# A change to a kernel

A Trainium2 kernel in raw Bass for eight cores. Each change is traced through the code before it is run; then its result is given, and at the end why.

## The inputs

From the reference program:

~~~python
kernel_name = 'mk_adj_preln_d2_adj_r2_20bb8a'
~~~

The reference program's inputs, by name, type and shape, before any split over the cores:

~~~text
x: float32 [8, 1024, 128]
adj: float32 [1024, 1024]
L0_gnn_Ws: float32 [3, 128, 128]
L0_gnn_bias: float32 [128]
L1_gnn_weight_1: float32 [128, 128, 7]
~~~

## The kernel

This version passes the check below. Parts that the changes do not touch are left out, as marked.

~~~python
from contextlib import ExitStack
import concourse.bass as bass
from concourse import mybir
F32 = mybir.dt.float32
F16 = mybir.dt.float16
BF16 = mybir.dt.bfloat16
I32 = mybir.dt.int32
ALU = mybir.AluOpType
ACT = mybir.ActivationFunctionType
AX = mybir.AxisListType
CORES = 8
P = 128
EXPONENT = 0x7F800000
ONE_ULP = 1 << 23
BIAS = 127
LEAST_DEGREE = 2.0 ** -45
PART_LOG = 14
PART = 2.0 ** PART_LOG
H_SCALE = 2.0 ** 11
ROW_ROOT = 32.5
EPS = 1e-5
SCALE_FIELD = 189
BATCHES = ((0, 1), (2,), (3,), (4,), (5,), (6,), (7,), (8,))
def build(nc, x, adj_t, w0, bias, w1, out):
    _, M, F = x.shape
    N = M * P
    HALF = N // 2
    Q = M // 2
    with ExitStack() as ctx:
        def sb(name, shape, dt=F32):
            return ctx.enter_context(nc.sbuf_tensor(name, shape, dt))
        def sem(name):
            return ctx.enter_context(nc.semaphore(name))
        A32 = sb("A32", [P, M, M, P])
        ATh = sb("ATh", [P, M, M, P], F16)
        ATl = sb("ATl", [P, M, M, P], F16)
        AZh = sb("AZh", [P, M, P], F16)
        AZl = sb("AZl", [P, M, P], F16)
        x_in = sb("x_in", [P, M, F])
        xb = sb("xb", [P, M, F])
        xn = sb("xn", [P, M, F])
        x2 = sb("x2", [P, M, F])
        R0 = sb("R0", [P, M, F])
        G = sb("G", [P, M, F])
        HW = sb("HW", [P, M, 2, F])
        HV = sb("HV", [P, M, 4, F])
        XV = sb("XV", [P, M, F])
        R = sb("R", [P, M, F])
# ... lines 49 to 54 left out
        wcat = [sb("w0_in", [P, 3, F]), sb("w1_in", [P, 7, F])]
        NB = [3, 4]
# ... lines 57 to 70 left out
        gmax = sb("gmax", [P, M + 1])
        gmax_bf = gmax[:, :].bitcast(BF16).rearrange("p (m h) -> p m h", h=2)
        gpow, scale, back = (sb(n, [P, M + 1]) for n in "gpow scale back".split())
        root_in, root, positive, rinv0, rinv, d0, d1, d2, dp, dinv, drho, dr2 = (
            sb(n, [P, M]) for n in "root_in root positive rinv0 rinv d0 d1 d2 dp dinv drho dr2".split())
        zw0, zrow1, alpha0, alpha1, ev2, ev3, ev4 = (
            sb(n, [P, M]) for n in "zw0 zrow1 alpha0 alpha1 ev2 ev3 ev4".split())
        squares = sb("squares", [P, 5])
# ... lines 79 to 82 left out
        wscale1, wback1, k0, c1k, dk = (
            sb(n, [P, 1]) for n in "wscale1 wback1 k0 c1k dk".split())
        c0, c0inv, c1, c1inv, c2, c2inv, c3, c3inv, c4, c4inv, grow, growp, growi, q2, q2p, q2i = (
            sb(n, [P, 1]) for n in
            "c0 c0inv c1 c1inv c2 c2inv c3 c3inv c4 c4inv grow growp growi q2 q2p q2i".split())
        def bank(name):
            return ctx.enter_context(nc.psum_tensor(name, [P, 512], F32))
        psY = [bank("psY0"), bank("psY1")]
        psT = [bank("psT0"), bank("psT1")]
        psW = [bank(f"psW{i}") for i in range(4)]
        Y_BANKS = (psY[0], psY[1], psW[0], psW[1], psW[2], psW[3], psT[0], psT[1])
        HW_BANKS = Y_BANKS[Q:]
        deg_ps = psY[0][:, 0:M]
        total_ps = psY[1][:, 0:M + 1]
        f_ps = psY[1][:, M + 1:M + 2]
        x_landed = [sem(f"x_landed{a}") for a in range(2)]
        adj_landed = [sem(f"adj_landed{k}") for k in range(M)]
        (w0_landed, w1_landed, bias_landed, out_landed, consts, ident_made, dve_step, w0_ready, w1_ready,
         gram, gram_max, total, scaled, at_hi, at_lo, at_lo_last, zd_hi, zd_lo,
         ln_var, ln_sd, ln_shift, xn_act, xn_pool, xn_dve, xT_done, hT_hi, hT_lo,
         w_hi, w_lo, w1_scaled, g_done, hw_done, hw_copied, g_copied, degrees, root_in_ready, root_ready, f_col, f_sum, z_scale,
         b_squares, b_roots, b_cols, b_row_ps, b_row, b_bc_ps, b_bound_read,
         z_hi, z_lo, y_done, r_made, r0_done, xb_done, x2_done, hv_ps, hv_copied, xv_made,
         result_made) = (sem(n) for n in """w0_landed w1_landed bias_landed out_landed consts ident_made dve_step w0_ready
         w1_ready gram gram_max total scaled at_hi at_lo at_lo_last zd_hi zd_lo
         ln_var ln_sd ln_shift xn_act xn_pool xn_dve xT_done hT_hi hT_lo
         w_hi w_lo w1_scaled g_done hw_done hw_copied g_copied degrees root_in_ready root_ready f_col f_sum z_scale
         b_squares b_roots b_cols b_row_ps b_row b_bc_ps b_bound_read
         z_hi z_lo y_done r_made r0_done xb_done x2_done hv_ps hv_copied xv_made result_made""".split())
        def half(a):
            return slice(a * HALF, (a + 1) * HALF)
        def node_tile(t):
            return slice(t * P, (t + 1) * P)
        def tiles(a):
            return range(a * Q, (a + 1) * Q)
        def in_bank(t):
            return slice((t % Q) * F, (t % Q + 1) * F)
        def g_tile(t):
            return psW[t // Q][:, in_bank(t)]
        def y_tile(p, t):
            if p == 2:
                return Y_BANKS[Q + t // 2][:, t % 2 * F:(t % 2 + 1) * F]
            return Y_BANKS[t][:, 0:F]
        def slot(r):
            return r + 1
        def batch_of(r):
            return [i for i, b in enumerate(BATCHES) if slot(r) in b][0]
        def y_count(p, t):
            return p * M + t + 1
        def z_ready(p, k):
            return p * M + k + 1
        def r_count(p, t):
            return {0: 0, 2: M, 3: 2 * M}[p] + t + 1
        def upper_half(ap):
            return ap.bitcast(BF16).rearrange("p (i h) -> p i h", h=2)[:, :, 1]
        block = ctx.enter_context(nc.Block())
        @block.sync
        def _(sp):
            def load_block(r):
                sp.dma_start(A32[:, r, :, :].rearrange("p k i -> p (k i)"), adj_t[r]).then_inc(adj_landed[r], 16)
            sp.dma_start(x_in[:, 0:Q, :], x[:, 0:Q, :]).then_inc(x_landed[0], 16)
            sp.dma_start(wcat[0][:, :, :], w0).then_inc(w0_landed, 16)
            sp.dma_start(x_in[:, Q:M, :], x[:, Q:M, :]).then_inc(x_landed[1], 16)
            for r in range(M):
                load_block(r)
            sp.dma_start(wcat[1][:, :, :], w1).then_inc(w1_landed, 16)
            sp.dma_start(bias_b[:, :], bias.partition_broadcast(P)).then_inc(bias_landed, 16)
            for t in range(M):
                sp.wait_ge(result_made, t + 1)
                sp.dma_start(out[t], result[:, t, :]).then_inc(out_landed, 16)
            sp.wait_ge(out_landed, 16 * M)
        @block.gpsimd
        def _(pool):
            nc.gpsimd.memset(ident[:, :], 0.0).then_inc(ident_made, 1)
            pool.wait_ge(ident_made, 1)
            nc.gpsimd.affine_select(out=ident[:, :], in_=ident[:, :], compare_op=ALU.not_equal, fill=1.0, base=0,
                                    pattern=[[-1, P]], channel_multiplier=1).then_inc(ident_made, 1)
            def zero_diagonal(out_ap, in_ap, done):
                nc.gpsimd.affine_select(out=out_ap, in_=in_ap, compare_op=ALU.not_equal, fill=0.0, base=0,
                                        pattern=[[-1, P]], channel_multiplier=1).then_inc(done, 1)
            def zero_hi(r):
                pool.wait_ge(at_hi, r + 1)
                zero_diagonal(AZh[:, r, :], ATh[:, r, r, :], zd_hi)
            def zero_lo(r):
                if r == M - 1:
                    pool.wait_ge(at_lo_last, 1)
                else:
                    pool.wait_ge(at_lo, r + 1)
                zero_diagonal(AZl[:, r, :], ATl[:, r, r, :], zd_lo)
            pool.wait_ge(w0_landed, 16)
            nc.gpsimd.tensor_tensor(wcat[0][:, 1, :], wcat[0][:, 1, :], wcat[0][:, 0, :], ALU.subtract).then_inc(w0_ready, 1)
            pool.wait_ge(w0_ready, 1)
            nc.gpsimd.tensor_scalar(wcat[0][:, 0, :], wcat[0][:, 0, :], 2.0, 1.0, ALU.mult, ALU.mult).then_inc(w0_ready, 1)
            pool.wait_ge(ln_shift, 1)
            for t in tiles(1):
                nc.gpsimd.tensor_scalar(xn[:, t, :], x_in[:, t, :], rstd[:, t:t + 1], shift[:, t:t + 1],
                                        ALU.mult, ALU.add).then_inc(xn_pool, 1)
            for r in range(M):
                zero_hi(r)
                zero_lo(r)
            pool.wait_ge(z_scale, 1)
            pool.wait_ge(w1_landed, 16)
            nc.gpsimd.tensor_tensor(wcat[1][:, 0:3, :], wcat[1][:, 0:3, :], wcat[1][:, 4:7, :], ALU.add).then_inc(w1_ready, 1)
            pool.wait_ge(bias_landed, 16)
            for a in range(2):
                pool.wait_ge(x_landed[a], 16)
                nc.gpsimd.tensor_tensor(xb[:, a * Q:(a + 1) * Q, :], x_in[:, a * Q:(a + 1) * Q, :],
                                        bias_b[:, :].unsqueeze(1).broadcast_to([P, Q, F]), ALU.add).then_inc(xb_done, 1)
            for a in range(2):
                pool.wait_ge(hw_copied, 2 * (a + 1))
# ... lines 193 to 195 left out
            for a in range(2):
                pool.wait_ge(ln_shift, 2 + a)
                t = tiles(a)[3]
                nc.gpsimd.tensor_scalar(xn[:, t, :], x2[:, t, :], rstd[:, t:t + 1], shift[:, t:t + 1],
                                        ALU.mult, ALU.add).then_inc(xn_pool, 1)
            for t in range(M):
                pool.wait_ge(x2_done, t + 1)
# ... lines 203 to 205 left out
        def _(act):
            def deviation(call, s):
                act.wait_ge(ln_var, call + 1)
                nc.scalar.activation(sd[:, s], var[:, s], ACT.Sqrt).then_inc(ln_sd, 1)
            def normalise(call, src, ts):
                act.wait_ge(ln_shift, call + 1)
                for t in ts:
                    nc.scalar.activation(xn[:, t, :], src[:, t, :], ACT.Identity, scale=rstd[:, t:t + 1],
                                         bias=shift[:, t:t + 1]).then_inc(xn_act, 1)
            def adjacency_hi(r):
                act.wait_ge(adj_landed[r], 16)
                act.wait_ge(scaled, batch_of(r) + 1)
                nc.scalar.activation(ATh[:, r, :, :], A32[:, r, :, :], ACT.Copy,
                                     scale=scale[:, slot(r):slot(r) + 1]).then_inc(at_hi, 1)
            def transposed(call, ps):
                act.wait_ge(xT_done, call + 1)
                nc.scalar.activation(hT[:, half(call)], ps[:, :], ACT.Relu, scale=1 / H_SCALE).then_inc(hT_hi, 1)
            def transposed_hi(call, ps):
                act.wait_ge(xT_done, call + 1)
                nc.scalar.activation(hTh[:, half(call % 2)], ps[:, :], ACT.Relu).then_inc(hT_hi, 1)
            def weights_hi():
                act.wait_ge(w1_scaled, 1)
                act.wait_ge(w1_ready, 1)
                nc.scalar.activation(Wh[:, :], wcat[1][:, 0:NB[1], :].rearrange("p k o -> p (k o)"), ACT.Copy,
                                     scale=wscale1[:, :]).then_inc(w_hi, 1)
            def split_hi(p, k, src, s):
                nc.scalar.activation(Zh[p % 2][:, k, :], src, ACT.Copy, scale=s).then_inc(z_hi, 1)
            def hw_to_sbuf(i):
                act.wait_ge(hw_done, i + 1)
                ps = HW_BANKS[i][:, :].rearrange("p (t w f) -> p t w f", t=2, w=2)
                nc.scalar.activation(HW[:, 2 * i:2 * i + 2, :, :], ps, ACT.Copy).then_inc(hw_copied, 1)
            def hv_to_sbuf(t):
                act.wait_ge(hv_ps, t + 1)
                nc.scalar.activation(HV[:, t, :, :].rearrange("p v f -> p (v f)"), psY[t % 2][:, :], ACT.Copy,
                                     scale=wback1[:, :]).then_inc(hv_copied, 1)
            act.wait_ge(consts, 5)
            nc.scalar.activation(first_root[:, :], seed[:, :], ACT.Sqrt)
            act.wait_ge(ident_made, 2)
            nc.scalar.activation(ident_bf[:, :], ident[:, :], ACT.Copy).then_inc(ident_made, 1)
            deviation(0, slice(0, M))
            normalise(0, x_in, tiles(0))
            adjacency_hi(0)
            transposed(0, psW[2])
            adjacency_hi(1)
            transposed(1, psW[3])
            for r in range(2, M):
                adjacency_hi(r)
            for a in range(2):
                act.wait_ge(g_done, (a + 1) * Q)
                nc.scalar.activation(G[:, a * Q:(a + 1) * Q, :].rearrange("p t f -> p (t f)"), psW[a][:, :],
                                     ACT.Copy).then_inc(g_copied, 1)
            act.wait_ge(root_in_ready, 1)
            nc.scalar.activation(root[:, :], root_in[:, :], ACT.Sqrt).then_inc(root_ready, 1)
            act.wait_ge(z_scale, 1)
            for k in range(M):
                act.wait_ge(g_copied, k // Q + 1)
                split_hi(0, k, G[:, k, :], zw0[:, k:k + 1])
            for i in range(Q):
                hw_to_sbuf(i)
            act.wait_ge(b_squares, 1)
            nc.scalar.activation(bcols[:, :], squares[:, :], ACT.Sqrt).then_inc(b_roots, 1)
            act.wait_ge(z_scale, 2)
            for t in range(M):
# ... lines 269 to 271 left out
            deviation(1, slice(0, Q))
            normalise(1, x2, tiles(0)[:1])
            transposed_hi(2, psW[0])
            act.wait_ge(z_scale, 3)
            hv_to_sbuf(0)
# ... lines 277 to 294 left out
        def _(pe):
            def norm_transposes(call, ps):
                for t in tiles(call % 2):
                    last = nc.tensor.transpose(ps[:, in_bank(t)], xn[:, t, :], ident[:, :])
                last.then_inc(xT_done, 1)
            def gram_of(blocks, ps):
                for i, b in enumerate(blocks):
                    last = nc.tensor.matmul(ps, upper_half(b), upper_half(b), start=(i == 0), stop=(i == len(blocks) - 1))
                return last
            def gram_bank(s):
                b = [i for i, batch in enumerate(BATCHES) if s in batch][0]
                i = BATCHES[b].index(s)
                return psT[b % 2][:, i * P:(i + 1) * P]
            def adjacency_gram(r):
                pe.wait_ge(adj_landed[r], 16)
                gram_of([A32[:, r, k, :] for k in range(M)], gram_bank(slot(r))).then_inc(gram, 1)
            def batch_total(b):
                pe.wait_ge(gram_max, b + 1)
                if b > 0:
                    pe.wait_ge(scaled, b)
                s = slice(BATCHES[b][0], BATCHES[b][-1] + 1)
                nc.tensor.matmul(total_ps[:, s], ones_bf[:, :], gmax_bf[:, s, 1], start=True, stop=True).then_inc(total, 1)
            def state_weights(out_ps, t, blocks):
                pe.wait_ge(hT_hi, t // Q + 1)
                return nc.tensor.matmul(out_ps, hT[:, node_tile(t)], wcat[0][:, blocks, :].rearrange("p k o -> p (k o)"),
                                        start=True, stop=True)
            def split_degrees(r):
                pe.wait_ge(at_hi, r + 1)
                pe.wait_ge(at_lo, r + 1)
                others = [k for k in range(M) if k != r]
                for part in (ATh, ATl):
                    for k in others:
                        nc.tensor.matmul(deg_ps[:, r:r + 1], part[:, r, k, :], ones_16[:, :],
                                         start=(part is ATh and k == others[0]), stop=False)
                pe.wait_ge(zd_hi, r + 1)
                nc.tensor.matmul(deg_ps[:, r:r + 1], AZh[:, r, :], ones_16[:, :], start=False, stop=False)
                pe.wait_ge(zd_lo, r + 1)
                nc.tensor.matmul(deg_ps[:, r:r + 1], AZl[:, r, :], ones_16[:, :], start=False, stop=True).then_inc(degrees, 1)
            def keep_clock_up(ps, n):
                for _ in range(n):
                    nc.tensor.matmul(ps[:, :], ident_bf[:, :], idle_src[:, :], start=True, stop=True)
            def first_products(t):
                state_weights(g_tile(t), t, slice(0, 1)).then_inc(g_done, 1)
            def second_products(i):
                for t in (2 * i, 2 * i + 1):
                    last = state_weights(HW_BANKS[i][:, t % 2 * 2 * F:(t % 2 + 1) * 2 * F], t, slice(1, 3))
                last.then_inc(hw_done, 1)
            def adjacency(p, t, k):
                if p < 2 and k == t:
                    return AZh[:, t, :], AZl[:, t, :]
                return ATh[:, t, k, :], ATl[:, t, k, :]
# ... lines 346 to 386 left out
            def hv_products(t):
                if t >= 2:
                    pe.wait_ge(hv_copied, t - 1)
                pe.wait_ge(w_lo, 1)
                pe.wait_ge(hT_lo, t // Q + 1)
                h, l, ps = hTh[:, node_tile(t)], hTl[:, node_tile(t)], psY[t % 2][:, :]
                nc.tensor.matmul(ps, h, Wh[:, :], start=True, stop=False)
                nc.tensor.matmul(ps, h, Wl[:, :], start=False, stop=False)
                nc.tensor.matmul(ps, l, Wh[:, :], start=False, stop=True).then_inc(hv_ps, 1)
            def column_of_product(k):
                for t in range(M):
                    product(2, t, [k])
            pe.wait_ge(ident_made, 3)
            pe.wait_ge(consts, 5)
            def gram_and_total(r, ps, fill):
                adjacency_gram(r)
                keep_clock_up(ps, fill)
                batch_total(r)
            keep_clock_up(psT[1], 2)
            pe.wait_ge(w0_ready, 2)
            gram_of([wcat[0][:, i, :] for i in range(NB[0])], gram_bank(0)).then_inc(gram, 1)
            keep_clock_up(psT[1], 2)
            gram_and_total(0, psT[1], 1)
            gram_and_total(1, psT[0], 1)
            pe.wait_ge(xn_act, Q)
            norm_transposes(0, psW[2])
            gram_and_total(2, psT[1], 1)
            pe.wait_ge(xn_pool, Q)
            norm_transposes(1, psW[3])
            adjacency_gram(3)
            split_degrees(0)
            batch_total(3)
            adjacency_gram(4)
            split_degrees(1)
            batch_total(4)
            adjacency_gram(5)
            keep_clock_up(psT[0], 1)
            split_degrees(2)
            batch_total(5)
            for t in tiles(0):
                first_products(t)
            adjacency_gram(6)
            split_degrees(3)
            batch_total(6)
            adjacency_gram(7)
            keep_clock_up(psT[0], 1)
            batch_total(7)
            split_degrees(4)
            for t in tiles(1):
                first_products(t)
            split_degrees(5)
            second_products(0)
            split_degrees(6)
            second_products(1)
            split_degrees(7)
            second_products(2)
            pe.wait_ge(f_col, 1)
            nc.tensor.matmul(f_ps, ones_bf[:, :], squares_bf[:, 1:2, 1], start=True, stop=True).then_inc(f_sum, 1)
            second_products(3)
            for k in range(M):
                for t in (0, 1):
# ... lines 448 to 452 left out
            pe.wait_ge(w1_ready, 1)
            gram_of([wcat[1][:, i, :] for i in range(NB[1])], psY[0][:, 0:P]).then_inc(gram, 1)
            product(0, 4, range(Q, M))
            product(0, 5, range(M))
# ... lines 457 to 470 left out
            product(1, M - 2, range(Q))
            pe.wait_ge(xn_act, Q + 1)
            pe.wait_ge(xn_dve, 1)
            pe.wait_ge(xn_pool, Q + 1)
            norm_transposes(2, psW[0])
            product(1, M - 2, range(Q, M))
# ... lines 477 to 481 left out
            hv_products(3)
            pe.wait_ge(xn_act, Q + 2)
            pe.wait_ge(xn_dve, 2)
            pe.wait_ge(xn_pool, Q + 2)
            norm_transposes(3, psW[1])
            column_of_product(1)
# ... lines 488 to 503 left out
        def _(dve):
            steps = [0]
            def step(instruction):
                instruction.then_inc(dve_step, 1)
                steps[0] += 1
                return steps[0]
            def tile_statistics(t, src, made=0):
                if made:
                    dve.wait_ge(x2_done, made)
                return step(nc.vector.bn_stats(bn6[:, t, :], src[:, t, :]))
            def norm_variance(ts, statistics):
                for t, n in zip(ts, statistics):
                    dve.wait_ge(dve_step, n)
                    last = nc.vector.bn_aggr(moments[:, t, :], bn6[:, t, :])
                dve.wait_ge(dve_step, step(last))
                s = slice(ts[0], ts[-1] + 1)
                nc.vector.tensor_scalar(var[:, s], moments[:, s, 1], EPS, None, ALU.add).then_inc(ln_var, 1)
            def norm_factors(call, s):
                dve.wait_ge(ln_sd, call + 1)
                n = step(nc.vector.reciprocal(r0[:, s], sd[:, s]))
                dve.wait_ge(dve_step, n)
                n = step(nc.vector.tensor_tensor(nt[:, s], r0[:, s], var[:, s], ALU.mult))
                dve.wait_ge(dve_step, n)
                n = step(nc.vector.scalar_tensor_tensor(nt2[:, s], nt[:, s], -0.5 * H_SCALE, r0[:, s], ALU.mult, ALU.mult))
                dve.wait_ge(dve_step, n)
                n = step(nc.vector.scalar_tensor_tensor(rstd[:, s], nt2[:, s], 1.5 * H_SCALE, r0[:, s], ALU.add, ALU.mult))
                dve.wait_ge(dve_step, n)
                nc.vector.scalar_tensor_tensor(shift[:, s], moments[:, s, 0], -1.0, rstd[:, s], ALU.mult,
                                               ALU.mult).then_inc(ln_shift, 1)
            def normalise(src, ts):
                for t in ts:
                    last = nc.vector.tensor_scalar(xn[:, t, :], src[:, t, :], moments[:, t, 0:1], rstd[:, t:t + 1],
                                                   ALU.subtract, ALU.mult)
                last.then_inc(xn_dve, 1)
            def transposed_lo(call, ps):
                h = half(call % 2)
                dve.wait_ge(hT_hi, call + 1)
                nc.vector.scalar_tensor_tensor(hTl[:, h], ps[:, :], 0.0, hTh[:, h], ALU.max, ALU.subtract).then_inc(hT_lo, 1)
            def power_of_two(out_ap, in_ap):
                return step(nc.vector.tensor_scalar(out_ap.bitcast(I32), in_ap.bitcast(I32), EXPONENT, None, ALU.bitwise_and))
            def half_exponent(out_ap, in_ap):
                return step(nc.vector.tensor_scalar(out_ap.bitcast(I32), in_ap.bitcast(I32), 1, EXPONENT,
                                                    ALU.logical_shift_right, ALU.bitwise_and))
            def inverse_power(out_ap, pow_ap, log):
                return nc.vector.tensor_scalar(out_ap.bitcast(I32), pow_ap.bitcast(I32), -1.0,
                                               float((2 * BIAS + log) * ONE_ULP), ALU.mult, ALU.add)
            def inverse_root(out_ap, half_ap, log):
                return nc.vector.tensor_scalar(out_ap.bitcast(I32), half_ap.bitcast(I32), -1.0,
                                               float((SCALE_FIELD + log) * ONE_ULP), ALU.mult, ALU.add)
            def batch_maximum(b):
                dve.wait_ge(gram, sum(len(batch) for batch in BATCHES[:b + 1]))
                n = len(BATCHES[b])
                s = slice(BATCHES[b][0], BATCHES[b][-1] + 1)
                nc.vector.tensor_reduce(gmax[:, s], psT[b % 2][:, 0:n * P].rearrange("p (m i) -> p m i", m=n), AX.X,
                                        ALU.max).then_inc(gram_max, 1)
            def batch_scale(b):
                dve.wait_ge(total, b + 1)
                s = slice(BATCHES[b][0], BATCHES[b][-1] + 1)
                n = half_exponent(gpow[:, s], total_ps[:, s])
                dve.wait_ge(dve_step, n)
                inverse_root(scale[:, s], gpow[:, s], PART_LOG).then_inc(scaled, 1)
                return n
            def adjacency_lo(r):
                dve.wait_ge(at_hi, r + 1)
                ks = slice(0, M)
                if r == M - 1:
                    nc.vector.scalar_tensor_tensor(ATl[:, r, r, :], A32[:, r, r, :], scale[:, slot(r):slot(r) + 1],
                                                   ATh[:, r, r, :], ALU.mult, ALU.subtract).then_inc(at_lo_last, 1)
                    ks = slice(0, M - 1)
                nc.vector.scalar_tensor_tensor(ATl[:, r, ks, :], A32[:, r, ks, :], scale[:, slot(r):slot(r) + 1],
                                               ATh[:, r, ks, :], ALU.mult, ALU.subtract).then_inc(at_lo, 1)
            def weights_lo():
                dve.wait_ge(w_hi, 1)
                nc.vector.scalar_tensor_tensor(Wl[:, :], wcat[1][:, 0:NB[1], :].rearrange("p k o -> p (k o)"), wscale1[:, :],
                                               Wh[:, :], ALU.mult, ALU.subtract).then_inc(w_lo, 1)
            def split_lo(p, k, src, s):
                nc.vector.scalar_tensor_tensor(Zl[p % 2][:, k, :], src, s, Zh[p % 2][:, k, :], ALU.mult,
                                               ALU.subtract).then_inc(z_lo, 1)
            nc.vector.memset(seed[:, :], 1.0).then_inc(consts, 1)
            nc.vector.memset(ones_bf[:, :], 1.0).then_inc(consts, 1)
            nc.vector.memset(ones_16[:, :], 1.0).then_inc(consts, 1)
            nc.vector.memset(ones_rows_bf[:, :], 1.0).then_inc(consts, 1)
            nc.vector.memset(idle_src[:, :], 0.0).then_inc(consts, 1)
            dve.wait_ge(x_landed[0], 16)
            statistics = [tile_statistics(t, x_in) for t in tiles(0)]
            dve.wait_ge(x_landed[1], 16)
            statistics += [tile_statistics(t, x_in) for t in tiles(1)]
            norm_variance(range(M), statistics)
            norm_factors(0, slice(0, M))
            batch_maximum(0)
            batch_scale(0)
            batch_maximum(1)
            batch_scale(1)
            adjacency_lo(0)
            batch_maximum(2)
            batch_scale(2)
            adjacency_lo(1)
            batch_maximum(3)
            batch_maximum(4)
            batch_scale(3)
            adjacency_lo(2)
            batch_scale(4)
            batch_maximum(5)
            adjacency_lo(3)
            batch_scale(5)
            batch_maximum(6)
            adjacency_lo(4)
            batch_scale(6)
            batch_maximum(7)
            adjacency_lo(5)
            dve.wait_ge(dve_step, batch_scale(7))
            n_back = step(nc.vector.tensor_scalar(back[:, :].bitcast(I32), gpow[:, :].bitcast(I32),
                                                  float((2 * BIAS - SCALE_FIELD - PART_LOG) * ONE_ULP), None, ALU.add))
            nc.vector.tensor_scalar(k0[:, :], scale[:, 0:1], 1 / 4, 2.0 ** 40, ALU.mult, ALU.min)
            adjacency_lo(6)
            adjacency_lo(7)
            dve.wait_ge(degrees, M)
            dve.wait_ge(dve_step, n_back)
            nc.vector.scalar_tensor_tensor(root_in[:, :], deg_ps, LEAST_DEGREE, back[:, 1:M + 1], ALU.max,
                                           ALU.mult).then_inc(root_in_ready, 1)
            n_pos = step(nc.vector.tensor_scalar(positive[:, :], deg_ps, 0.0, None, ALU.is_gt))
            dve.wait_ge(root_in_ready, 1)
            n = step(nc.vector.reciprocal(rinv0[:, :], root_in[:, :]))
            dve.wait_ge(dve_step, n)
            n_rinv = step(nc.vector.tensor_tensor(rinv[:, :], rinv0[:, :], positive[:, :], ALU.mult))
            dve.wait_ge(dve_step, n_rinv)
            nc.vector.tensor_reduce(squares[:, 1:2], rinv[:, :], AX.X, ALU.max).then_inc(f_col, 1)
            dve.wait_ge(root_ready, 1)
            n = step(nc.vector.reciprocal(d0[:, :], root[:, :]))
            dve.wait_ge(dve_step, n)
            n = step(nc.vector.tensor_tensor(d1[:, :], d0[:, :], root_in[:, :], ALU.mult))
            n_dp = step(nc.vector.tensor_tensor(dp[:, :], d0[:, :], positive[:, :], ALU.mult))
            dve.wait_ge(dve_step, n)
            n = step(nc.vector.scalar_tensor_tensor(d2[:, :], d1[:, :], -0.5, d0[:, :], ALU.mult, ALU.mult))
            dve.wait_ge(f_sum, 1)
            n_f = half_exponent(fpow[:, :], f_ps)
            dve.wait_ge(dve_step, n)
            n_d = step(nc.vector.scalar_tensor_tensor(dinv[:, :], d2[:, :], 1.5, dp[:, :], ALU.add, ALU.mult))
            dve.wait_ge(dve_step, n_f)
            n = step(inverse_root(frinv[:, :], fpow[:, :], 0))
            dve.wait_ge(dve_step, n)
            nc.vector.tensor_scalar(zw0[:, :], dinv[:, :], frinv[:, :], k0[:, :], ALU.mult, ALU.mult).then_inc(z_scale, 1)
            n_c0 = step(nc.vector.tensor_scalar(c0[:, :], frinv[:, :], k0[:, :], None, ALU.mult))
            n_2 = step(nc.vector.tensor_tensor(drho[:, :], rinv[:, :], gmax[:, 1:M + 1], ALU.mult))
            nc.vector.tensor_reduce(squares[:, 0:1], gmax[:, 1:M + 1], AX.X, ALU.max)
            nc.vector.tensor_scalar(squares[:, 4:5], gmax[:, 0:1], 1.0, None, ALU.mult)
            dve.wait_ge(dve_step, n_c0)
            n_c0 = step(inverse_power(c0inv[:, :], c0[:, :], 0))
            dve.wait_ge(dve_step, n_2)
            n_2 = step(nc.vector.tensor_tensor(dr2[:, :], drho[:, :], rinv[:, :], ALU.mult))
            dve.wait_ge(dve_step, n_2)
            n_sq = step(nc.vector.tensor_reduce(squares[:, 2:3], dr2[:, :], AX.X, ALU.max))
            dve.wait_ge(dve_step, n_c0)
            n_alpha = step(nc.vector.scalar_tensor_tensor(alpha0[:, :], dinv[:, :], c0inv[:, :], back[:, 1:M + 1],
                                                          ALU.mult, ALU.mult))
            for k in range(M):
                dve.wait_ge(z_hi, z_ready(0, k))
                split_lo(0, k, G[:, k, :], zw0[:, k:k + 1])
            dve.wait_ge(dve_step, n_alpha)
            def first_sum(t):
                dve.wait_ge(y_done, t + 1)
                dve.wait_ge(hw_copied, t // 2 + 1)
                nc.vector.scalar_tensor_tensor(R[:, t, :], y_tile(0, t), alpha0[:, t:t + 1], HW[:, t, 1, :],
                                               ALU.mult, ALU.subtract).then_inc(r_made, 1)
            def first_lo(t):
                dve.wait_ge(r_made, r_count(0, t))
                dve.wait_ge(z_hi, z_ready(1, t))
                split_lo(1, t, R[:, t, :], zrow1[:, t:t + 1])
            first_sum(0)
            first_sum(1)
            dve.wait_ge(gram, M + 2)
            dve.wait_ge(dve_step, n_sq)
            nc.vector.tensor_reduce(squares[:, 3:4], psY[0][:, 0:P], AX.X, ALU.max).then_inc(b_squares, 1)
            first_sum(2)
            dve.wait_ge(b_roots, 1)
            nc.vector.tensor_scalar(bcolp[:, :].bitcast(I32), bcols[:, :].bitcast(I32), EXPONENT, None,
                                    ALU.bitwise_and).then_inc(b_cols, 1)
            first_sum(3)
            dve.wait_ge(b_row_ps, 1)
            n = step(nc.vector.tensor_reduce(bmax[:, :], psY[0][0:5, 0:P], AX.X, ALU.max))
            dve.wait_ge(dve_step, n)
            nc.vector.tensor_scalar(bdiag[:, :], ident_bf[0:5, 0:5], bmax[:, :], None, ALU.mult).then_inc(b_row, 1)
            first_sum(4)
            dve.wait_ge(b_bc_ps, 1)
            nc.vector.tensor_scalar(bound[:, :], psY[0][:, 0:5], 2.0, 2.0 ** -50, ALU.mult, ALU.max).then_inc(b_bound_read, 1)
            dve.wait_ge(b_bound_read, 1)
            n = step(nc.vector.tensor_scalar(grow[:, :], bound[:, 2:3], ROW_ROOT, 1.0, ALU.mult, ALU.add))
# ... lines 691 to 697 left out
            n = step(inverse_power(growi[:, :], growp[:, :], -1))
            dve.wait_ge(dve_step, n_2)
            dve.wait_ge(dve_step, n)
            n = step(nc.vector.tensor_scalar(c1[:, :], c1k[:, :], growi[:, :], None, ALU.mult))
            dve.wait_ge(dve_step, n)
            nc.vector.tensor_scalar(zrow1[:, :], dinv[:, :], c1[:, :], None, ALU.mult).then_inc(z_scale, 1)
            n_c1 = step(inverse_power(c1inv[:, :], c1[:, :], 0))
            first_sum(5)
            for t in range(4):
                first_lo(t)
            first_sum(6)
            for t in range(4, 6):
                first_lo(t)
            first_sum(7)
            for t in range(6, M):
                first_lo(t)
            nc.vector.tensor_scalar(wback1[:, :], bound[:, 3:4], 0.5 / (PART * H_SCALE), None, ALU.mult)
            dve.wait_ge(dve_step, n_w)
            nc.vector.tensor_scalar(q2[:, :], bound[:, 0:1], ROW_ROOT, 1.0, ALU.mult, ALU.add).then_inc(w1_scaled, 1)
            n = step(nc.vector.tensor_scalar(c2inv[:, :], bound[:, 3:4], 4 / PART, None, ALU.mult))
            dve.wait_ge(w1_scaled, 1)
            n_q = power_of_two(q2p[:, :], q2[:, :])
            dve.wait_ge(dve_step, n_c1)
            n_alpha = step(nc.vector.scalar_tensor_tensor(alpha1[:, :], dinv[:, :], c1inv[:, :], back[:, 1:M + 1],
                                                          ALU.mult, ALU.mult))
            dve.wait_ge(dve_step, n)
            n = step(inverse_power(c2[:, :], c2inv[:, :], 0))
            nc.vector.tensor_scalar(ev2[:, :], back[:, 1:M + 1], c2inv[:, :], None, ALU.mult)
            dve.wait_ge(dve_step, n_q)
            n_q = step(inverse_power(q2i[:, :], q2p[:, :], -1))
            n_3 = step(nc.vector.tensor_scalar(c3inv[:, :], c2inv[:, :], q2p[:, :], 2.0, ALU.mult, ALU.mult))
            dve.wait_ge(dve_step, n)
            dve.wait_ge(dve_step, n_q)
            n = step(nc.vector.tensor_scalar(c3[:, :], c2[:, :], q2i[:, :], None, ALU.mult))
            dve.wait_ge(dve_step, n_3)
            n_4 = step(nc.vector.tensor_scalar(c4inv[:, :], c3inv[:, :], q2p[:, :], 2.0, ALU.mult, ALU.mult))
            nc.vector.tensor_scalar(ev3[:, :], back[:, 1:M + 1], c3inv[:, :], None, ALU.mult)
            dve.wait_ge(dve_step, n)
            nc.vector.tensor_scalar(c4[:, :], c3[:, :], q2i[:, :], None, ALU.mult).then_inc(z_scale, 1)
            dve.wait_ge(dve_step, n_4)
            n_ev = step(nc.vector.tensor_scalar(ev4[:, :], back[:, 1:M + 1], c4inv[:, :], None, ALU.mult))
            weights_lo()
            def second_state(t):
                dve.wait_ge(y_done, y_count(1, t))
                nc.vector.scalar_tensor_tensor(x2[:, t, :], y_tile(1, t), alpha1[:, t:t + 1], R0[:, t, :],
                                               ALU.mult, ALU.add).then_inc(x2_done, 1)
                return tile_statistics(t, x2, t + 1)
            def hv_lo(t):
                dve.wait_ge(hv_copied, t + 1)
                dve.wait_ge(z_hi, z_ready(2, t))
                split_lo(2, t, HV[:, t, 0, :], c2[:, :])
            dve.wait_ge(dve_step, n_alpha)
            dve.wait_ge(r0_done, 2)
            norm_variance(tiles(0), [second_state(t) for t in tiles(0)])
            norm_factors(1, slice(0, Q))
            normalise(x2, tiles(0)[1:3])
            statistics = [second_state(t) for t in tiles(1)[:2]]
            transposed_lo(2, psW[0])
            statistics += [second_state(t) for t in tiles(1)[2:]]
            norm_variance(tiles(1), statistics)
            norm_factors(2, slice(Q, M))
            normalise(x2, tiles(1)[1:3])
            dve.wait_ge(z_scale, 3)
            hv_lo(0)
            hv_lo(1)
            transposed_lo(3, psW[1])
            for t in range(2, M):
                hv_lo(t)
            dve.wait_ge(dve_step, n_ev)
            for p, v, ev, s in ((2, 1, ev2, c3), (3, 2, ev3, c4)):
                for t in range(M):
# ... lines 769 to 781 left out
_INS = ["x", "adj", "L0_gnn_Ws", "L0_gnn_bias", "L1_gnn_weight_1"]
def kernel(**inputs):
# ... lines 784 to 789 left out
    B, N, F = a["x"].shape
    M = N // P
# ... lines 792 to 797 left out
    for name in _INS:
        shape = a[name].shape[1:] if name == "x" else a[name].shape
        args.append(nc.dram_tensor(f"in_{name}_dram", shape, _mybir.dt.from_np(a[name].dtype), kind="ExternalInput").ap())
    args.append(nc.dram_tensor("out_0_dram", (M, P, F), _mybir.dt.float32, kind="ExternalOutput").ap())
# ... lines 802 to 806 left out
~~~

## The check

Each version is built for the chip and then run in the instruction-level simulator with its race detector on. The run must end, and the outputs must be finite and agree with the reference within bounds. A version can fail by a data race, a semaphore race, a deadlock, NaN or inf, wrong values, a read of memory that it has not written, or a refusal by the build. The simulator fills memory that was never written with NaN and refuses most reads of bytes that still belong to an earlier tile. The race detector takes semaphore waits and drains, with what follows from them, as order. Queue order serves between TensorE's matmuls and transposes, except in the row-tile case below; on another engine it does not order a compute instruction's write after an earlier compute instruction's read, whatever the distance. It also counts as data races, when nothing orders them, two engines on one PSUM bank and 32-partition quadrant, reads included; two matmuls from different row tiles of one tiling mode into one bank and quadrant; and two Pool instructions in which different Q7 cores both read or both write the same 16 partitions, the cores being counted from each operand's start partition. A wait on an engine's compute instruction covers its earlier compute instructions. Most reads of SBUF or PSUM bytes last written under another tensor's name are refused, padding included.

## Change 1, to the kernel above

~~~diff
--- before.py
+++ after.py
@@ -20,7 +20,7 @@
 ROW_ROOT = 32.5
 EPS = 1e-5
 SCALE_FIELD = 189
-BATCHES = ((0, 1), (2,), (3,), (4,), (5,), (6,), (7,), (8,))
+BATCHES = ((0,), (1,), (2, 3), (4, 5), (6, 7, 8))
 def build(nc, x, adj_t, w0, bias, w1, out):
     _, M, F = x.shape
     N = M * P
@@ -124,7 +124,7 @@
                 return Y_BANKS[Q + t // 2][:, t % 2 * F:(t % 2 + 1) * F]
             return Y_BANKS[t][:, 0:F]
         def slot(r):
-            return r + 1
+            return r
         def batch_of(r):
             return [i for i, b in enumerate(BATCHES) if slot(r) in b][0]
         def y_count(p, t):
@@ -141,9 +141,11 @@
             def load_block(r):
                 sp.dma_start(A32[:, r, :, :].rearrange("p k i -> p (k i)"), adj_t[r]).then_inc(adj_landed[r], 16)
             sp.dma_start(x_in[:, 0:Q, :], x[:, 0:Q, :]).then_inc(x_landed[0], 16)
+            load_block(0)
+            sp.dma_start(x_in[:, Q:M, :], x[:, Q:M, :]).then_inc(x_landed[1], 16)
+            load_block(1)
             sp.dma_start(wcat[0][:, :, :], w0).then_inc(w0_landed, 16)
-            sp.dma_start(x_in[:, Q:M, :], x[:, Q:M, :]).then_inc(x_landed[1], 16)
-            for r in range(M):
+            for r in range(2, M):
                 load_block(r)
             sp.dma_start(wcat[1][:, :, :], w1).then_inc(w1_landed, 16)
             sp.dma_start(bias_b[:, :], bias.partition_broadcast(P)).then_inc(bias_landed, 16)
@@ -169,6 +171,8 @@
                 else:
                     pool.wait_ge(at_lo, r + 1)
                 zero_diagonal(AZl[:, r, :], ATl[:, r, r, :], zd_lo)
+            zero_hi(0)
+            zero_lo(0)
             pool.wait_ge(w0_landed, 16)
             nc.gpsimd.tensor_tensor(wcat[0][:, 1, :], wcat[0][:, 1, :], wcat[0][:, 0, :], ALU.subtract).then_inc(w0_ready, 1)
             pool.wait_ge(w0_ready, 1)
@@ -177,7 +181,7 @@
             for t in tiles(1):
                 nc.gpsimd.tensor_scalar(xn[:, t, :], x_in[:, t, :], rstd[:, t:t + 1], shift[:, t:t + 1],
                                         ALU.mult, ALU.add).then_inc(xn_pool, 1)
-            for r in range(M):
+            for r in range(1, M):
                 zero_hi(r)
                 zero_lo(r)
             pool.wait_ge(z_scale, 1)
@@ -242,14 +246,19 @@
             nc.scalar.activation(first_root[:, :], seed[:, :], ACT.Sqrt)
             act.wait_ge(ident_made, 2)
             nc.scalar.activation(ident_bf[:, :], ident[:, :], ACT.Copy).then_inc(ident_made, 1)
+            adjacency_hi(0)
             deviation(0, slice(0, M))
-            normalise(0, x_in, tiles(0))
-            adjacency_hi(0)
+            adjacency_hi(1)
+            normalise(0, x_in, tiles(0)[:2])
+            adjacency_hi(2)
+            adjacency_hi(3)
+            normalise(0, x_in, tiles(0)[2:])
+            adjacency_hi(4)
+            adjacency_hi(5)
             transposed(0, psW[2])
-            adjacency_hi(1)
             transposed(1, psW[3])
-            for r in range(2, M):
-                adjacency_hi(r)
+            adjacency_hi(6)
+            adjacency_hi(7)
             for a in range(2):
                 act.wait_ge(g_done, (a + 1) * Q)
                 nc.scalar.activation(G[:, a * Q:(a + 1) * Q, :].rearrange("p t f -> p (t f)"), psW[a][:, :],
@@ -402,37 +411,31 @@
                 adjacency_gram(r)
                 keep_clock_up(ps, fill)
                 batch_total(r)
-            keep_clock_up(psT[1], 2)
-            pe.wait_ge(w0_ready, 2)
-            gram_of([wcat[0][:, i, :] for i in range(NB[0])], gram_bank(0)).then_inc(gram, 1)
-            keep_clock_up(psT[1], 2)
-            gram_and_total(0, psT[1], 1)
-            gram_and_total(1, psT[0], 1)
+            keep_clock_up(psW[0], 4)
+            gram_and_total(0, psW[0], 1)
+            keep_clock_up(psW[0], 2)
+            gram_and_total(1, psW[0], 1)
+            adjacency_gram(2)
+            split_degrees(0)
+            adjacency_gram(3)
+            batch_total(2)
+            adjacency_gram(4)
+            adjacency_gram(5)
+            split_degrees(1)
+            batch_total(3)
+            pe.wait_ge(xn_pool, Q)
+            norm_transposes(1, psW[3])
+            adjacency_gram(6)
+            split_degrees(2)
             pe.wait_ge(xn_act, Q)
             norm_transposes(0, psW[2])
-            gram_and_total(2, psT[1], 1)
-            pe.wait_ge(xn_pool, Q)
-            norm_transposes(1, psW[3])
-            adjacency_gram(3)
-            split_degrees(0)
-            batch_total(3)
-            adjacency_gram(4)
-            split_degrees(1)
+            split_degrees(3)
+            pe.wait_ge(w0_ready, 2)
+            adjacency_gram(7)
+            gram_of([wcat[0][:, i, :] for i in range(NB[0])], gram_bank(M)).then_inc(gram, 1)
             batch_total(4)
-            adjacency_gram(5)
-            keep_clock_up(psT[0], 1)
-            split_degrees(2)
-            batch_total(5)
-            for t in tiles(0):
-                first_products(t)
-            adjacency_gram(6)
-            split_degrees(3)
-            batch_total(6)
-            adjacency_gram(7)
-            keep_clock_up(psT[0], 1)
-            batch_total(7)
             split_degrees(4)
-            for t in tiles(1):
+            for t in range(M):
                 first_products(t)
             split_degrees(5)
             second_products(0)
@@ -586,40 +589,35 @@
             nc.vector.memset(idle_src[:, :], 0.0).then_inc(consts, 1)
             dve.wait_ge(x_landed[0], 16)
             statistics = [tile_statistics(t, x_in) for t in tiles(0)]
+            batch_maximum(0)
             dve.wait_ge(x_landed[1], 16)
-            statistics += [tile_statistics(t, x_in) for t in tiles(1)]
+            statistics += [tile_statistics(t, x_in) for t in tiles(1)[:1]]
+            batch_scale(0)
+            statistics += [tile_statistics(t, x_in) for t in tiles(1)[1:]]
             norm_variance(range(M), statistics)
+            batch_maximum(1)
+            adjacency_lo(0)
+            batch_scale(1)
             norm_factors(0, slice(0, M))
-            batch_maximum(0)
-            batch_scale(0)
-            batch_maximum(1)
-            batch_scale(1)
-            adjacency_lo(0)
             batch_maximum(2)
             batch_scale(2)
             adjacency_lo(1)
+            adjacency_lo(2)
             batch_maximum(3)
+            batch_scale(3)
+            adjacency_lo(3)
+            adjacency_lo(4)
             batch_maximum(4)
-            batch_scale(3)
-            adjacency_lo(2)
-            batch_scale(4)
-            batch_maximum(5)
-            adjacency_lo(3)
-            batch_scale(5)
-            batch_maximum(6)
-            adjacency_lo(4)
-            batch_scale(6)
-            batch_maximum(7)
+            dve.wait_ge(dve_step, batch_scale(4))
             adjacency_lo(5)
-            dve.wait_ge(dve_step, batch_scale(7))
             n_back = step(nc.vector.tensor_scalar(back[:, :].bitcast(I32), gpow[:, :].bitcast(I32),
                                                   float((2 * BIAS - SCALE_FIELD - PART_LOG) * ONE_ULP), None, ALU.add))
-            nc.vector.tensor_scalar(k0[:, :], scale[:, 0:1], 1 / 4, 2.0 ** 40, ALU.mult, ALU.min)
+            nc.vector.tensor_scalar(k0[:, :], scale[:, M:M + 1], 1 / 4, 2.0 ** 40, ALU.mult, ALU.min)
             adjacency_lo(6)
             adjacency_lo(7)
             dve.wait_ge(degrees, M)
             dve.wait_ge(dve_step, n_back)
-            nc.vector.scalar_tensor_tensor(root_in[:, :], deg_ps, LEAST_DEGREE, back[:, 1:M + 1], ALU.max,
+            nc.vector.scalar_tensor_tensor(root_in[:, :], deg_ps, LEAST_DEGREE, back[:, 0:M], ALU.max,
                                            ALU.mult).then_inc(root_in_ready, 1)
             n_pos = step(nc.vector.tensor_scalar(positive[:, :], deg_ps, 0.0, None, ALU.is_gt))
             dve.wait_ge(root_in_ready, 1)
@@ -644,9 +642,9 @@
             dve.wait_ge(dve_step, n)
             nc.vector.tensor_scalar(zw0[:, :], dinv[:, :], frinv[:, :], k0[:, :], ALU.mult, ALU.mult).then_inc(z_scale, 1)
             n_c0 = step(nc.vector.tensor_scalar(c0[:, :], frinv[:, :], k0[:, :], None, ALU.mult))
-            n_2 = step(nc.vector.tensor_tensor(drho[:, :], rinv[:, :], gmax[:, 1:M + 1], ALU.mult))
-            nc.vector.tensor_reduce(squares[:, 0:1], gmax[:, 1:M + 1], AX.X, ALU.max)
-            nc.vector.tensor_scalar(squares[:, 4:5], gmax[:, 0:1], 1.0, None, ALU.mult)
+            n_2 = step(nc.vector.tensor_tensor(drho[:, :], rinv[:, :], gmax[:, 0:M], ALU.mult))
+            nc.vector.tensor_reduce(squares[:, 0:1], gmax[:, 0:M], AX.X, ALU.max)
+            nc.vector.tensor_scalar(squares[:, 4:5], gmax[:, M:M + 1], 1.0, None, ALU.mult)
             dve.wait_ge(dve_step, n_c0)
             n_c0 = step(inverse_power(c0inv[:, :], c0[:, :], 0))
             dve.wait_ge(dve_step, n_2)
@@ -654,7 +652,7 @@
             dve.wait_ge(dve_step, n_2)
             n_sq = step(nc.vector.tensor_reduce(squares[:, 2:3], dr2[:, :], AX.X, ALU.max))
             dve.wait_ge(dve_step, n_c0)
-            n_alpha = step(nc.vector.scalar_tensor_tensor(alpha0[:, :], dinv[:, :], c0inv[:, :], back[:, 1:M + 1],
+            n_alpha = step(nc.vector.scalar_tensor_tensor(alpha0[:, :], dinv[:, :], c0inv[:, :], back[:, 0:M],
                                                           ALU.mult, ALU.mult))
             for k in range(M):
                 dve.wait_ge(z_hi, z_ready(0, k))
@@ -718,11 +716,11 @@
             dve.wait_ge(w1_scaled, 1)
             n_q = power_of_two(q2p[:, :], q2[:, :])
             dve.wait_ge(dve_step, n_c1)
-            n_alpha = step(nc.vector.scalar_tensor_tensor(alpha1[:, :], dinv[:, :], c1inv[:, :], back[:, 1:M + 1],
+            n_alpha = step(nc.vector.scalar_tensor_tensor(alpha1[:, :], dinv[:, :], c1inv[:, :], back[:, 0:M],
                                                           ALU.mult, ALU.mult))
             dve.wait_ge(dve_step, n)
             n = step(inverse_power(c2[:, :], c2inv[:, :], 0))
-            nc.vector.tensor_scalar(ev2[:, :], back[:, 1:M + 1], c2inv[:, :], None, ALU.mult)
+            nc.vector.tensor_scalar(ev2[:, :], back[:, 0:M], c2inv[:, :], None, ALU.mult)
             dve.wait_ge(dve_step, n_q)
             n_q = step(inverse_power(q2i[:, :], q2p[:, :], -1))
             n_3 = step(nc.vector.tensor_scalar(c3inv[:, :], c2inv[:, :], q2p[:, :], 2.0, ALU.mult, ALU.mult))
@@ -731,11 +729,11 @@
             n = step(nc.vector.tensor_scalar(c3[:, :], c2[:, :], q2i[:, :], None, ALU.mult))
             dve.wait_ge(dve_step, n_3)
             n_4 = step(nc.vector.tensor_scalar(c4inv[:, :], c3inv[:, :], q2p[:, :], 2.0, ALU.mult, ALU.mult))
-            nc.vector.tensor_scalar(ev3[:, :], back[:, 1:M + 1], c3inv[:, :], None, ALU.mult)
+            nc.vector.tensor_scalar(ev3[:, :], back[:, 0:M], c3inv[:, :], None, ALU.mult)
             dve.wait_ge(dve_step, n)
             nc.vector.tensor_scalar(c4[:, :], c3[:, :], q2i[:, :], None, ALU.mult).then_inc(z_scale, 1)
             dve.wait_ge(dve_step, n_4)
-            n_ev = step(nc.vector.tensor_scalar(ev4[:, :], back[:, 1:M + 1], c4inv[:, :], None, ALU.mult))
+            n_ev = step(nc.vector.tensor_scalar(ev4[:, :], back[:, 0:M], c4inv[:, :], None, ALU.mult))
             weights_lo()
             def second_state(t):
                 dve.wait_ge(y_done, y_count(1, t))
~~~

### Trace

**Step 1. The hunks in order.**
- `BATCHES`: five batches of sizes 1, 1, 2, 2, 3. `slot(r)` is now `r`, so w0 takes slot 8.
- SP: blocks 0 and 1 load earlier and w0 later. Semaphores `x_landed`, `w0_landed`, `adj_landed`.
- Pool: `zero_hi(0)` and `zero_lo(0)` move ahead of the w0 work; the later loop starts at 1.
- ACT: `adjacency_hi` is interleaved with `deviation`, `normalise` and `transposed`.
- PE: idle matmuls go to `psW[0]`; new order of grams, totals, degrees and transposes; `norm_transposes(1, psW[3])` now stands before `norm_transposes(0, psW[2])`.
- DVE: new order of statistics, maxima, scales and `adjacency_lo`; `k0` reads `scale[:, M:M + 1]`.
- Slices of `gmax` and `back` shift from `1:M + 1` to `0:M`, and from column 0 to column M.

**Step 2. Batch counts.** `batch_maximum(b)` waits for `gram` at 1, 2, 4, 6, 9. PE increments for adj 0, 1, 2, 3, 4, 5, 6, 7 and then w0, which makes 9. Batch 4 is slots 6, 7, 8, complete at 9. The later `gram_of` on w1 gives 10, and DVE waits for `M + 2` = 10. The counts agree. `gram_bank(M)` finds slot 8 in batch 4 at index 2, columns 256 to 383 of `psT[0]`, inside 512.

**Step 3. Are gram banks rewritten before DVE has read them?** Batch 2 writes `psT[0]`, last read by `batch_maximum(0)`. `batch_total(0)` waited for `gram_max` ≥ 1 earlier on PE. Batch 3 writes `psT[1]`; `batch_total(1)` waited for `gram_max` ≥ 2. Batch 4 writes `psT[0]` from `adjacency_gram(6)` on; `batch_total(2)` waited for 3. While DVE reads one psT bank, PE is in the other, or in psY0 or psY1. Closed by `pe.wait_ge(gram_max, b + 1)`.

**Step 4. total_ps in psY1.** `batch_total(b)` waits for `scaled` ≥ b, which is the `inverse_root` of batch b-1; DVE waited for its `half_exponent` read before that. No two engines meet in psY1 through batch 4. `f_ps` follows `f_col`, later still on DVE.

**Step 5. Could the new orders deadlock?**
- First trip: PE total 0 needs max 0. DVE issues it after the first four statistics, and scale 0 after one more. ACT `adjacency_hi(0)` needs `scaled` 1. `deviation(0)` needs `ln_var`, which DVE reaches before any wait on `at_hi`. DVE `adjacency_lo(0)` then needs `at_hi` 1.
- Middle: `batch_maximum(2)` needs `gram` 4, so PE must pass `split_degrees(0)`: `at_lo` 1 is already issued and Pool does `zero_hi(0)`, `zero_lo(0)` first. `batch_scale(3)` needs PE past `split_degrees(1)`: `at_lo` 2 comes earlier on DVE, and Pool's zero of 1 comes after `ln_shift` 1, also earlier.
- Last: `batch_maximum(4)` needs PE past `split_degrees(3)`, thus `at_lo` 4, from `adjacency_lo(3)`, issued before it. `xn_act` ≥ 4 comes from ACT before `adjacency_hi(4)`.

No cycle appears.

**Step 6. keep_clock_up on psW[0].** It writes 512 columns with `idle_src`, after `consts` 5 and `ident_made` 3. The first other use of the bank is `first_products`, on PE itself, and ACT reads it after `g_done` 4. Harmless.

**Step 7. Swapped transposes.** What does `xT_done` mean now? PE issues:
`norm_transposes(1, psW[3])`, with `last.then_inc(xT_done, 1)`, so `xT_done` becomes 1 when psW[3] is filled.
Then come `adjacency_gram(6)`, `split_degrees(2)`, the `xn_act` wait, and `norm_transposes(0, psW[2])`, which makes it 2.
ACT runs `transposed(0, psW[2])`:
`act.wait_ge(xT_done, call + 1)` with call 0, so it waits for 1 and then reads all of `psW[2]` into `hT[:, half(0)]`.
The value 1 is given by the transposes into psW[3], not psW[2]. Before the change, call 0 came first and value 1 meant psW[2].

**Step 8. Does another chain order that read after call 0's transposes?** Before `transposed(0)`, ACT waits in `adjacency_hi(5)` for `adj_landed[5]` and for `scaled` ≥ 4. `scaled` 4 follows `total` 4, from `batch_total(3)`, which stands on PE before both transposes. `normalise` waits for `ln_shift` 1 only. Nothing ACT has waited for lies after `norm_transposes(0, ...)` in PE order. The converse direction, PE writing psW[2] after the read, is not ordered either: PE's waits there are `xn_act` 4, raised before `adjacency_hi(4)`, plus `at_hi` 3. The PE writes of psW[2] and the ACT read of it are therefore unordered on every schedule.

**Step 9. How does it show?** After `batch_total(3)` PE does four transposes, the wait for `adj_landed[6]`, eight gram matmuls, the degree columns and then call 0. ACT does two copies of 1024 columns, about 1 µs each by the Trainium skill's ScalarE figures, then the read. The two arrive close together. If ACT is earlier, psW[2] has had no writer at all among the printed lines (idle matmuls now go to `psW[0]`), so memory never written would be read; if later, values come out right. Either way the detector has a write and a read of one bank with no wait between them. The PSUM page of the Trainium skill calls for a semaphore guard by bank and quadrant, which this wait no longer provides.

**Step 10. Is it a semaphore race instead?** Both increments of `xT_done` come from PE in order, so the value 1 is always met by the same increment. The wait is unambiguous but names the wrong bank. `transposed(1, psW[3])` waits for 2, which covers both calls.

**Step 11. k0.** `scale[:, M:M + 1]` is written by `inverse_root` in `batch_scale(4)`. `batch_scale` returns the step of `half_exponent`, so `dve.wait_ge(dve_step, batch_scale(4))` does not cover `inverse_root`. `adjacency_lo(5)` waits for `at_hi` 6, which rests on `scaled` 4, not 5. So `k0` follows its writer by queue position only, with two DVE instructions between. The old column 0 was covered through waits on later batches. The Trainium skill warns that a Vector read after write wants a semaphore, though it measures that one intervening op removes staleness. This is a possible second unordered pair, of the same kind.

**Step 12. Slices.** `back[:, 0:M]` and `gmax[:, 0:M]` match slots 0 to 7, and `gmax[:, M:M + 1]` is w0's. All columns are written by the five batches. The remap is consistent in the printed lines.

**Step 13. Weighing.** The psW[2] read is unordered on every schedule and outranks the possible `k0` pair; both would be reported as data races. An unwritten read of psW[2] is the alternative showing. Forecast: a data race on psW[2] between PE's `norm_transposes(0)` and ACT's `transposed(0)`.

Verdict before the run: it fails with a data race (chance of passing: 3 in 100).

### Result

The version failed with a data race.

~~~text
PsumBankConflict: PSUM bank conflict (core 0): PE WRITE(psW2) and the earlier Activation READ(psW2) both use PSUM bank 6, partitions 0-31, and nothing orders them: the earlier instruction is Activation instruction #14 and engine PE is only synchronized with Activation instructions through #11.
Prior Instruction I-205 : ACT Activation wait:S[xT_done]>=1 out=[dt.float32@hT_set:[[1024, 128], [1, 512]]] in=[dt.float32@psW2_set:[[512, 128], [1, 512]], 0, 0.00048828125, 0] func=ActivationFunctionType.Relu  update:S[hT_hi]++1
Current Instruction I-496 :  PE Matmult wait:S[xn_act]>=4 out=[dt.float32@psW2_set:[[512, 128], [1, 128]]] in=[dt.float32@ident_set:[[128, 128], [1, 128]], dt.float32@xn_set:[[1024, 128], [1, 128]]] start_tensor_calc=True stop_tensor_calc=True is_transpose=True tile_size=(128, 128) tile_position=(0, 0) 
~~~

## Trying a fix

Step 7 found this fault. `PE WRITE(psW2)` is I-496, a transpose of `norm_transposes(0, psW[2])` waiting for `xn_act` 4. I-205 is `transposed(0, psW[2])`, released by `xT_done` 1, which the psW[3] call now supplies. It must wait for 2. The unguarded `k0` read of step 11 is mended too, with `scaled` 5.

~~~diff
--- before.py
+++ after.py
@@ -223,5 +223,5 @@
                                      scale=scale[:, slot(r):slot(r) + 1]).then_inc(at_hi, 1)
             def transposed(call, ps):
-                act.wait_ge(xT_done, call + 1)
+                act.wait_ge(xT_done, 2)
                 nc.scalar.activation(hT[:, half(call)], ps[:, :], ACT.Relu, scale=1 / H_SCALE).then_inc(hT_hi, 1)
             def transposed_hi(call, ps):
@@ -613,4 +613,5 @@
             n_back = step(nc.vector.tensor_scalar(back[:, :].bitcast(I32), gpow[:, :].bitcast(I32),
                                                   float((2 * BIAS - SCALE_FIELD - PART_LOG) * ONE_ULP), None, ALU.add))
+            dve.wait_ge(scaled, len(BATCHES))
             nc.vector.tensor_scalar(k0[:, :], scale[:, M:M + 1], 1 / 4, 2.0 ** 40, ALU.mult, ALU.min)
             adjacency_lo(6)
~~~

With `xT_done` at 2 both transpose groups have finished, so either read by ACT is ordered and the swapped PE order stays. No cycle arises: before its second group PE needs only `at_hi` 3, `xn_act` 4 and the matching DVE and Pool counts, all raised before ACT waits. `scaled` reaches 5 ahead of the `k0` wait in the DVE queue. The remaining risk is another pair in the large reordering or in left-out lines, hidden until now. Chance of passing: 87 in 100.

The patched version passed the check.

The pass confirms that waiting for both transpose groups cures the psW[2] race; the patched version was not run on a chip. The wait on `scaled` was not tested alone. PE's order stays, but half 0 can no longer be read before both groups finish. The forecast's "all raised before ACT waits" is false: PE also needs `adj_landed[6]` from SP, and Pool may raise `zd_hi` 3 later. Those counts merely do not depend on ACT's wait.

## Why change 1 failed

The deciding rule is from the check and the PSUM page of the Trainium skill: two engines on one bank and quadrant need an order between them. In the first kernel PE ran call 0 before call 1, and that order protected the same ACT lines.

A chip could be harmed too (not run). ACT can read the bank before its data is there, and the PSUM page says an overlapping access raises `PSUM_COLLISION` with wrong reads.

The trace in hindsight. Steps 7 and 8 decided it, and both hold.

Step 3 is false in "PE is in the other, or in psY0 or psY1": during `batch_maximum(0)`, `gram_and_total(0, psW[0], 1)` can also write `psW[0]`. Its conclusion stands.

Step 9's "arrive close together" is a guess; the message shows only that ACT read first.

Step 11's `k0` doubt is not settled by the runs, so step 13's "both would be reported as data races" says more than is known of that pair. The message does not name it, and the patched version adds `dve.wait_ge(scaled, len(BATCHES))` together with the other edit, so it no longer has the doubtful read.

To carry over. When producers that share one counting semaphore are reordered, recount which producer reaches each value and compare it with the bank or tile that every waiter of that value then reads.
